# Shifted-window attention block, feed-forward, then a top-six block MLP mix

A Trainium2 kernel in raw Bass, and a series of changes to it. Each change is traced through the code, then its result is given.

Image pairs sit on 128 partitions, 64 channels per half, and stages of normalisation, window attention, feed-forward and block scoring run one after another, each in its own `nc.Block()`. In the last stage the tensor engine gathers the six picked blocks, runs a two-layer MLP, and the vector engine adds the bias into four row tiles of `rec`. Sync stores each tile to `rec_dram` and, once `rec_out[h]` shows both tiles of a half, loads the rows back into `grid`, a view of `xs`, raising `rec_in[h]`. The tensor engine then multiplies `grid` by `ow` into `psb[0]` and `psb[1]`, the vector engine adds each half into `x1`, and sync stores the pair. The semaphores `s["mixed"]` and `s["added"]` pass the two banks back and forth between the tensor and vector engines.

## The inputs

The reference program's inputs, by name, type and shape:

~~~text
x: float32 [32, 64, 32, 32]
L0_conv_qkv_w: float32 [64, 192]
L0_conv_qkv_b: float32 [192]
L0_conv_proj_w: float32 [64, 64]
L0_conv_proj_b: float32 [64]
L0_conv_meta_w1: float32 [2, 128]
L0_conv_meta_b1: float32 [128]
L0_conv_meta_w2: float32 [128, 4]
L0_conv_meta_b2: float32 [4]
L0_conv_tau: float32 [4]
L0_conv_ln1_g: float32 [64]
L0_conv_ln1_b: float32 [64]
L0_conv_ln2_g: float32 [64]
L0_conv_ln2_b: float32 [64]
L0_conv_ffn_w1: float32 [64, 256]
L0_conv_ffn_b1: float32 [256]
L0_conv_ffn_w2: float32 [256, 64]
L0_conv_ffn_b2: float32 [64]
L1_conv_conv_w: float32 [16, 64]
L1_conv_W1: float32 [448, 448]
L1_conv_b1: float32 [448]
L1_conv_W2: float32 [448, 448]
L1_conv_b2: float32 [448]
L1_conv_out_w: float32 [64, 7]
~~~

## The kernel

This version passes the check below. Parts that the changes do not touch are left out, as marked.

~~~python
from contextlib import ExitStack
import numpy as np
import concourse.bass as bass
from concourse import mybir
F32 = mybir.dt.float32
U32 = mybir.dt.uint32
ALU = mybir.AluOpType
ACT = mybir.ActivationFunctionType
X = mybir.AxisListType.X
B, C, H, W = 32, 64, 32, 32
PAIRS = B // 2
PIX = H * W
WS, SHIFT, HEADS = 8, 4, 4
DH = C // HEADS
TOK = WS * WS
UNITS = 2 * PAIRS
COLS = 512
WIN = 8
DUOS = 4 * UNITS
FFN = 4 * C
META = 128
SPAN = 2 * WS - 1
NORM_FLOOR = 1e-18
HALVES = ((0, 64), (64, 128))
ACT_HEADS, POOL_HEADS = range(0, 3), range(3, 4)
EXP_LN = "natural_log_exp_and_others"
BLOCKS = 16
TOP = 6
OC = C // 10 + 1
INDIM = TOP * C + TOK
MT = INDIM // 4
OUTDIM = TOK * OC
def after(eng, sem, count, limit=None):
    if isinstance(count, int):
        if limit is not None:
            count = min(count, limit)
        if count <= 0:
            return
    eng.wait_ge(sem, count)
def there(index, limit):
    return not isinstance(index, int) or 0 <= index < limit
def build(nc, x, qkv_w, proj_w, meta_w1, meta_b1, meta_w2, meta_b2, ffn_w1, ffn_b1, ffn_w2,
          conv_w, mlp_w1, mlp_b1, mlp_w2, mlp_b2, out_w, c_vecs, c_consts, c_rel, c_mask, c_iota,
          rec_dram, bias_dram, out):
    with ExitStack() as whole:
        def sb(stack, name, shape, dt=F32):
            return stack.enter_context(nc.sbuf_tensor(name, shape, dt))
        def ps(stack, name, shape):
            return stack.enter_context(nc.psum_tensor(name, shape, F32))
        def sem(stack, name):
            return stack.enter_context(nc.semaphore(name))
# ... lines 52 to 61 left out
        def columns(a):
            return a.rearrange("c (h w) -> c w h", w=W)
        RING = 6
# ... lines 65 to 73 left out
        def piece(image, windows, r0, c0, wi, t0, t1, w0, w1, x0, x1):
            img = image.rearrange("c (h w) -> c h w", w=W)[:, r0:r0 + t1 - t0, c0:c0 + (w1 - w0) * (x1 - x0)]
            win = windows.rearrange("c (i j y x) -> c i y j x", i=2, j=4, y=WS)[:, wi, t0:t1, w0:w1, x0:x1]
            return img.rearrange("c h (j x) -> c h j x", x=x1 - x0), win
        def group_norm(stage, raw, dst, arrived, rstd_ps):
            n = {k: sem(stage, f"gn1_{k}") for k in
                 ("sum_ps", "sums", "mean", "centred", "square", "sq_ps", "sqsum", "var", "ln", "rstd",
# ... lines 81 to 85 left out
            mean_rows = mean_group[:, C - DH:C + DH]
            def sum_rows(eng, bank, src):
                for e in range(2):
                    for g in range(4):
# ... lines 90 to 92 left out
                return last
            def fold(eng, dst, bank):
                return eng.tensor_reduce(dst, bank[:, 0:128].rearrange("c (h w) -> c w h", w=W), X, ALU.add)
            def place(eng, p, j, factors):
# ... lines 97 to 102 left out
            def tensor(eng, p):
# ... lines 104 to 116 left out
                if there(p, PAIRS):
                    after(eng, n["sqsum"], p + 1)
                    after(eng, n["ln"], p)
                    eng.matmul(var_ps[:, 0:W], spread_image, sqsum[:, p % 4], start=True, stop=True).then_inc(n["var"], 1)
            def vector(eng, p):
                if there(p + 1, PAIRS):
# ... lines 123 to 152 left out
            def pool(eng, p):
                if there(p - 1, PAIRS):
                    after(eng, n["rstd"], 2 * p - 1)
                    place(eng, p - 1, 1, rstd[:, (p - 1) % 4]).then_inc(n["second_half"], 1)
            def run(eng, step, at={}):
                for p in range(-1, PAIRS + 1):
                    step(eng, p)
                    if p in at:
                        at[p](eng)
# ... lines 162 to 178 left out
        with ExitStack() as stage:
# ... lines 180 to 211 left out
            def column(v):
                return v.rearrange("(c a) -> c a", a=1)
# ... lines 214 to 221 left out
            def x_arrives(eng, p):
                eng.wait_ge(x_in[p % RING], 32 * (p // RING + 1))
            n1, gn_run, gn_v, gn_t, gn_a, gn_p = group_norm(stage, raw, xu, x_arrives, [bias_ps, rstd_ps])
            def bias_tensor(pe):
                pe.wait_ge(hid_ready, 1)
                pe.matmul(bias_ps[0:HEADS, 0:SPAN * SPAN], mw2[:, :], hid[:, :], start=True, stop=True)\
                  .then_inc(bias_ps_ready, 1)
# ... lines 229 to 249 left out
            def bias_load(act):
                act.wait_ge(bias_out, 16)
                for lo, hi in HALVES:
                    act.dma_start(bias_q[lo:hi], bias_dram.rearrange("h (q k) -> q h k", k=TOK)).then_inc(bias_in, 16)
            def bias_table(pool):
                pool.wait_ge(bias_in, 32)
# ... lines 256 to 263 left out
            def weights_there(eng):
                eng.wait_ge(w_in, 16 * len(loads))
            WP_READY = 10
            def prepare_tensor(pe):
# ... lines 268 to 273 left out
            with nc.Block() as block:
                @block.sync
                def _(sp):
                    sp.dma_start(consts[:, :], c_consts).then_inc(consts_in, 16)
                    for p in range(PAIRS):
                        after(sp, n1["first_half"], p - RING + 1)
                        after(sp, n1["second_half"], p - RING + 1)
                        for a, (lo, hi) in enumerate(HALVES):
                            sp.dma_start(raw[lo:hi, p % RING], x_pairs[a, :, p]).then_inc(x_in[p % RING], 16)
                @block.scalar
                def _(act):
                    act.preload_act_table_set(EXP_LN)
                    for dst, src in meta_loads:
                        act.dma_start(dst, src).then_inc(meta_in, 16)
                    act.wait_ge(meta_in, 16 * len(meta_loads))
                    bias_scalar(act)
                    act.wait_ge(chain, 4)
                    gn_run(act, gn_a, {2: bias_spread, 5: bias_load})
                @block.gpsimd
                def _(pool):
                    pool.memset(wv[:, :], 0.0).then_inc(zeroed, 1)
                    pool.wait_ge(zeroed, 1)
                    for dst, src in loads:
                        pool.dma_start(dst, src).then_inc(w_in, 16)
                    for k in range(2):
                        pool.memset(vd[k][:, :, :, :, :], 0.0)
                    gn_run(pool, gn_p, {9: bias_table})
                @block.vector
                def _(dve):
                    links = [0]
                    def link(ins):
                        links[0] += 1
                        ins.then_inc(chain, 1)
                        dve.wait_ge(chain, links[0])
                    link(dve.memset(eps[:, 0:1], 1e-5))
                    link(dve.memset(eps[:, 1:2], NORM_FLOOR))
                    dve.wait_ge(consts_in, 16)
                    link(dve.tensor_scalar(mean_image, sum_image, 1.0 / C, None, ALU.mult))
                    link(dve.tensor_scalar(mean_group[:, :], sum_image, 1.0 / (C * H), None, ALU.mult))
                    def prepare(dve):
                        weights_there(dve)
                        link(dve.tensor_scalar(tau_sb[:, :], tau_rows, 0.01, None, ALU.max))
                        link(dve.reciprocal(tau_sb[:, :], tau_sb[:, :]))
                        for h, spread in enumerate((spread_even, spread_odd)):
                            last = dve.tensor_scalar(spread_keys[:, h], spread, tau_sb[:, 0:1], None, ALU.mult)
                        link(last)
                        link(dve.tensor_reduce(small[:, 0:1], pw[:, :], X, ALU.add))
                        link(dve.tensor_scalar(small[:, 1:2], small[:, 0:1], -1.0 / C, None, ALU.mult))
                        link(dve.tensor_scalar(wp[:, :], pw[:, :], small[:, 1:2], None, ALU.add))
                        assert links[0] == WP_READY
                        dve.wait_ge(bp_mean, 1)
                        link(dve.tensor_tensor(bp[:, 0:1], proj_bias, bp_ps[:, 0:1], ALU.subtract))
                        link(dve.tensor_tensor(bp[:, 0:1], bp[:, 0:1], bp_ps[:, 1:2], ALU.add))
                    gn_run(dve, gn_v, {3: prepare})
                @block.tensor
                def _(pe):
                    pe.wait_ge(meta_in, 16 * len(meta_loads))
                    pe.matmul(hid_ps[:, 0:SPAN * SPAN], mw1[:, :], rel[:, :], start=True, stop=True)\
                      .then_inc(hid_ps_ready, 1)
                    pe.wait_ge(chain, 4)
                    bias_tensor(pe)
                    gn_run(pe, gn_t, {3: prepare_tensor})
        forward_loads = [(fw1[lo:hi, a], ffn_w1.rearrange("c (m h) -> c m h", m=2)) for a, (lo, hi) in enumerate(HALVES)]
        forward_loads += [(fw2_in[:, :, :], ffn_w2.rearrange("(m h) c -> h m c", m=2)), (fb1[:, :], ffn_b1)]
        with ExitStack() as stage:
# ... lines 339 to 343 left out
            KEPT = 4
# ... lines 345 to 360 left out
            forward_zero = sem(stage, "forward_zero")
            def rows(n):
                return slice(32 * n, 32 * (n + 1))
            WINDOWS = [(i, m, w) for i in range(2) for m in range(2) for w in range(2)]
# ... lines 365 to 369 left out
            def project_keys(pe, p):
                if there(p, PAIRS):
                    after(pe, s["keys_odd"], 2 * p)
                    project(pe, a_ps, wk, p, "k_ps")
# ... lines 374 to 426 left out
            def turn(pe, p, b):
                if there(p, PAIRS):
# ... lines 429 to 433 left out
                    last.then_inc(s["turned"], 1)
            def mix(pe, p, a):
                if there(p, PAIRS):
                    pe.wait_ge(s["exped"], 8 * p + 4 * a + 4)
                    if a == 0:
                        if there(p + 1, PAIRS):
                            pe.wait_ge(s["queries"], 2 * (p + 1) + 2)
                        else:
                            pe.wait_ge(s["normed"], 2 * (p - 2) + 2)
                    else:
                        pe.wait_ge(s["heads"], 2 * p + 1)
                        if there(p + 2, PAIRS):
                            pe.wait_ge(s["q_out"], 2 * (p + 2) + 2)
                    for i, m, w in WINDOWS:
                        at = 4 * i + 2 * m + w
                        for j in range(2):
                            for hp in range(2):
                                pe.matmul(b_ps[0][rows(2 * j + hp), TOK * at:TOK * (at + 1)], vd[p % 2][:, WIN * j + at, a, hp],
                                          pt[a][2 * hp + j][:, 2 * i + m, TOK * w:TOK * (w + 1)], start=True, stop=True)
                    for j in range(2):
                        for hp in range(2):
                            last = pe.matmul(b_ps[1][rows(2 * j + hp), :], ones, pt[a][2 * hp + j][:, :, :],
                                             start=True, stop=True)
                    last.then_inc(s["mixed"], 1)
            def project_heads(pe, p):
                if there(p, PAIRS):
# ... lines 460 to 505 left out
            def norm_exp(act, p):
                if there(p, PAIRS):
                    act.wait_ge(s["norm_ln"], p + 1)
                    act.activation(rn[:, :], rn[:, :], ACT.Exp, scale=-0.5).then_inc(s["rnorm"], 1)
# ... lines 510 to 525 left out
            def sum_recip(act, p, a):
                if there(p, PAIRS):
                    act.wait_ge(s["mixed"], 2 * p + a + 1)
                    after(act, s["heads"], 2 * p + a)
                    act.activation(rsum[:, :], b_ps[1][:, :], ACT.Ln).then_inc(s["sum_ln"], 1)
# ... lines 531 to 550 left out
            def var_exp(act, p):
                if there(p, PAIRS):
                    act.wait_ge(s["var_ln"], p + 1)
                    act.activation(rv[:, :], rv[:, :], ACT.Exp, scale=-0.5).then_inc(s["rstd"], 1)
# ... lines 555 to 580 left out
            def normalise(dve, p, j):
                if there(p, PAIRS):
                    dve.wait_ge(s["rstd_ps"], p + 1)
                    dve.scalar_tensor_tensor(cc[j][:, :], cc[j][:, :], g1, b_ps[j][:, :], ALU.mult, ALU.mult)\
                       .then_inc(s["normed"], 1)
            def square(pool, p, a, src, dst, arrived, done):
                if there(p, PAIRS):
                    pool.wait_ge(s[arrived], 2 * p + a + 1)
                    after(pool, s["norm_ps"], p)
                    pool.tensor_tensor(dst[a][:, :], src[a][:, :], src[a][:, :], ALU.mult).then_inc(s[done], 1)
            def square_projected(pool, p, j):
                if there(p, PAIRS):
# ... lines 593 to 602 left out
            def skip(pool, p, j):
                if there(p, PAIRS):
                    pool.wait_ge(s["normed"], 2 * p + j + 1)
                    pool.tensor_tensor(cc[j][:, :], xu[:, 2 * p + j], cc[j][:, :], ALU.add).then_inc(s["skipped"], 1)
            STEPS = range(PAIRS + 4)
            def tensor_step(pe, n):
# ... lines 609 to 692 left out
            with nc.Block() as block:
                @block.tensor
                def _(pe):
                    for n in STEPS:
                        tensor_step(pe, n)
                @block.scalar
                def _(act):
                    act.preload_act_table_set(EXP_LN)
                    for n in STEPS:
                        scalar_step(act, n)
                @block.vector
                def _(dve):
                    for n in STEPS:
                        vector_step(dve, n)
                @block.sync
                def _(sp):
                    sp.wait_ge(forward_zero, 1)
                    for dst, src in forward_loads:
                        sp.dma_start(dst, src).then_inc(forward_in, 16)
                @block.gpsimd
                def _(pool):
                    pool.memset(fw1[:, :, :, :], 0.0).then_inc(forward_zero, 1)
                    for n in STEPS:
                        pool_step(pool, n)
        attention.close()
        TURN = 128 + 4
# ... lines 719 to 722 left out
        with ExitStack() as stage:
# ... lines 724 to 726 left out
            FORWARD_LINKS = 6
            SETS = UNITS // 4
# ... lines 729 to 745 left out
            group_rows = mean_group[:, C - DH:C + DH]
            def rows(n):
                return slice(32 * n, 32 * (n + 1))
            def hidden(pe, i, k, half):
                u = 4 * i + k
                if there(u, UNITS):
# ... lines 752 to 766 left out
            def variances(pe, b):
                if there(b, SETS):
# ... lines 769 to 772 left out
                    last.then_inc(s["var_ps"], 1)
            def spread_rstd(pe, b, half):
                if there(b, SETS):
                    pe.wait_ge(s["rstd"], b + 1)
# ... lines 777 to 780 left out
                    last.then_inc(s["rstd_ps"], 1)
            def sum_rows(pe, src):
                for e in range(2):
                    for g in range(4):
# ... lines 785 to 800 left out
            def pair_mean(pe, b, k):
                p = 2 * b + k
                if there(p, PAIRS):
                    pe.wait_ge(s["sums"], p + 1)
                    pe.matmul(n_ps[:, 0:W], spread_image, sums[:, k], start=True, stop=True).then_inc(s["mean"], 1)
            def pair_square_sum(pe, b, k):
                p = 2 * b + k
# ... lines 808 to 858 left out
            def unroll_pieces(j):
                for r0, t0, t1 in ([(SHIFT, 0, 16)], [(16 + SHIFT, 0, 12), (0, 12, 16)])[j]:
                    yield r0, SHIFT, t0, t1, 0, W - SHIFT
                    yield r0, 0, t0, t1, W - SHIFT, W
            def place(dve, b, k):
                u = 4 * b + k
                if there(u, UNITS):
# ... lines 866 to 874 left out
                    last.then_inc(s["placed"], 1)
            def fold(dve, dst):
                return dve.tensor_reduce(dst, n_ps[:, 0:128].rearrange("c (h w) -> c w h", w=W), X, ALU.add)
            def fold_sum(dve, b, k):
# ... lines 879 to 895 left out
            STEPS = range(SETS + 3)
# ... lines 897 to 951 left out
            with nc.Block() as block:
                @block.sync
                def _(sp):
                    for lo, hi in HALVES:
                        sp.dma_start(cw_in[lo:hi, :], conv_w).then_inc(s["w_in"], 16)
                    for p in range(PAIRS):
                        after(sp, s["placed"], 2 * p - 2)
                        for a, (lo, hi) in enumerate(HALVES):
                            sp.dma_start(xr[lo:hi, p % 2], x_pairs[a, :, p]).then_inc(x_back[p % 2], 16)
                @block.gpsimd
                def _(pool):
                    pool.memset(turn[:, :, :], 0.0).then_inc(s["zero"], 1)
                    pool.wait_ge(s["zero"], 1)
                    pool.wait_ge(s["w_in"], 32)
                    pool.tensor_copy(turn[:, :, 0:128], ident.unsqueeze(1).broadcast_to([128, 8, 128]))\
                        .then_inc(s["zero"], 1)
                    for a, (lo, hi) in enumerate(HALVES):
                        pool.wait_ge(s["zero"], 2 + a)
                        pool.tensor_copy(
                            turn[lo:hi, :, 128:TURN].rearrange("c g (b a) -> c g b a", a=2)[:, :, :, a],
                            cw_in[lo:hi, :].rearrange("c (g b) -> c g b", b=2)).then_inc(s["zero"], 1)
                    pool.wait_ge(s["zero"], 4)
                    for p in range(PAIRS):
                        pool.wait_ge(s["centred"], p + 1)
                        after(pool, s["sq_ps"], p - 1)
                        pool.tensor_tensor(square[:, p % 2], xs[:, p], xs[:, p], ALU.mult).then_inc(s["square"], 1)
                @block.vector
                def _(dve):
                    links = [0]
                    def link(ins):
                        links[0] += 1
                        ins.then_inc(s["chain"], 1)
                        dve.wait_ge(s["chain"], links[0])
                    dve.wait_ge(forward_in, 16 * len(forward_loads))
                    link(dve.tensor_reduce(fsum[:, :, 0], fw2_in[:, :, :], X, ALU.add))
                    link(dve.tensor_scalar(fsum[:, :, 1], fsum[:, :, 0], -1.0 / C, None, ALU.mult))
                    link(dve.tensor_tensor(fw2[:, :, :], fw2_in[:, :, :],
                                           fsum[:, :, 1].unsqueeze(2).broadcast_to([128, 2, C]), ALU.add))
                    dve.wait_ge(s["b2_mean"], 1)
                    link(dve.tensor_tensor(fb2[:, :], ffn_bias, c_ps[:, 0:1], ALU.subtract))
                    link(dve.tensor_tensor(fb1s[:, :], fb1[:, :], c_ps[:, 1:3], ALU.add))
                    link(dve.tensor_tensor(b12[:, :], b1, b2, ALU.add))
                    assert links[0] == FORWARD_LINKS
                    for n in STEPS:
                        vector_step(dve, n)
                @block.tensor
                def _(pe):
                    pe.wait_ge(forward_in, 16 * len(forward_loads))
                    pe.matmul(c_ps[:, 0:1], mean_image, ffn_bias, start=True, stop=True)
                    for m in range(2):
                        last = pe.matmul(c_ps[:, m + 1:m + 2], fw1[:, 0, m], b1, start=True, stop=True)
                    last.then_inc(s["b2_mean"], 1)
                    for n in STEPS:
                        tensor_step(pe, n)
                @block.scalar
                def _(act):
                    act.wait_ge(forward_in, 16 * len(forward_loads))
                    act.wait_ge(s["chain"], FORWARD_LINKS)
                    for n in range(SETS + 1):
                        scalar_step(act, n)
        yt = xs[:, :, :].rearrange("c p (g n) -> c p g n", g=8)
        scores = sb(whole, "scores_sb", [128, PAIRS, 8, 2])
        raw_scores = sb(whole, "raw_scores", [128, PAIRS, 8, 2 * 2])
        tail_in = sem(whole, "tail_in")
        tail_zero = sem(whole, "tail_zero")
        w1 = sb(whole, "w1", [128, TOP // 2, INDIM])
        w1s = sb(whole, "w1s", [128, INDIM])
        w2 = sb(whole, "w2", [MT, 4, OUTDIM])
        mb = sb(whole, "mb", [MT, 4])
        mb2r = sb(whole, "mb2r", [128, OUTDIM])
        ow = sb(whole, "ow", [128, 128])
        iota = sb(whole, "iota", [128, TOK])
        PICKS = 32
        r = sb(whole, "r", [128, 2, 64, PICKS])
        st_t = sb(whole, "st_t", [128, 2, 256])
        tail_loads = [(iota[:, :], c_iota),
                      (w1[:, :, :], mlp_w1[0:TOP * C].rearrange("(s k) n -> k s n", k=2 * C)),
                      (w2[:, :, :], mlp_w2.rearrange("(m k) n -> k m n", k=MT)), (mb[:, :], mlp_b1),
                      (mb2r[:, :], mlp_b2.rearrange("(a n) -> a n", a=1).broadcast_to([128, OUTDIM]))]
        for a, (lo, hi) in enumerate(HALVES):
            tail_loads += [(w1s[lo:hi, :], mlp_w1[TOP * C:INDIM]), (ow[OC * a:OC * (a + 1), lo:hi], out_w)]
        with ExitStack() as stage:
            s = {k: sem(stage, "y_" + k) for k in
                 ("var_ps", "ln", "rstd", "scaled_a", "scaled_b", "turned", "turn_copied")}
            ynow = sb(stage, "ynow", [128, 2, PIX])
            rstd = sb(stage, "rstd", [128, PAIRS, W])
            turn_ps = [ps(stage, f"turn_ps{k}", [128, 2, TURN]) for k in range(4)]
            var_ps = ps(stage, "var_ps", [128, COLS])
            POOL_ROWS, VECTOR_ROWS = range(0, 1), range(1, 4)
            def turns(eng, step):
                for p in range(2):
                    step(p, p)
                with eng.Fori(1, PAIRS // 2) as i:
                    step(2 * i, 0)
                    step(2 * i + 1, 1)
            def blocks(k, gp):
                return ynow[:, k, 128 * gp:128 * (gp + 1)]
            def scale(eng, p, k, rows_of_blocks, done):
                after(eng, s["turned"], 4 * (p - 1))
                shape = [128, 4, WS, WS]
                for gy in rows_of_blocks:
                    last = eng.tensor_tensor(
                        ynow[:, k].rearrange("c (y x h w) -> c y x h w", y=4, x=4, h=WS)[:, gy],
                        xs[:, p].rearrange("c (y h x w) -> c y x h w", y=4, x=4, h=WS)[:, gy],
                        rstd[:, p].rearrange("c (x w) -> c x w", x=4).unsqueeze(2).broadcast_to(shape), ALU.mult)
                last.then_inc(s[done], 1)
# ... lines 1058 to 1072 left out
            with nc.Block() as block:
                @block.sync
                def _(sp):
                    sp.wait_ge(tail_zero, 1)
                    for dst, src in tail_loads:
                        sp.dma_start(dst, src).then_inc(tail_in, 16)
                @block.gpsimd
                def _(pool):
                    pool.memset(ow[:, :], 0.0).then_inc(tail_zero, 1)
                    pool.memset(st_t[:, :, :], 0.0)
                    pool.memset(r[:, 0], 0.0)
                    pool.wait_ge(s["rstd"], 1)
                    turns(pool, lambda p, k: scale(pool, p, k, POOL_ROWS, "scaled_a"))
                    pool.memset(r[:, 1], 0.0).then_inc(tail_zero, 1)
                @block.vector
                def _(dve):
                    dve.wait_ge(s["rstd"], 1)
                    turns(dve, lambda p, k: scale(dve, p, k, VECTOR_ROWS, "scaled_b"))
                @block.scalar
                def _(act):
                    act.preload_act_table_set(EXP_LN)
                    every = rstd[:, :, :].rearrange("c p w -> c (p w)")
                    act.wait_ge(s["var_ps"], 1)
                    act.activation(every, var_ps[:, :], ACT.Ln, bias=eps[:, 0:1]).then_inc(s["ln"], 1)
                    act.wait_ge(s["ln"], 1)
                    act.activation(every, every, ACT.Exp, scale=-0.5).then_inc(s["rstd"], 1)
                    turns(act, lambda p, k: scalar_turn(act, p, k))
                @block.tensor
                def _(pe):
                    pe.matmul(var_ps[:, :], spread_image, sqsums[:, :, :].rearrange("c p w -> c (p w)"),
                              start=True, stop=True).then_inc(s["var_ps"], 1)
                    turns(pe, lambda p, k: tensor_turn(pe, p, k))
        with ExitStack() as stage:
            s = {k: sem(stage, "t_" + k) for k in (
                "own", "rows", "exped", "pick", "picked_t", "picked_a", "picked_b", "st_t", "st_copied", "gathered",
                "gathered_copied", "feat_ps", "feat_a", "feat_b", "hid_ps", "hid", "rec_ps", "rec", "mixed",
                "added", "stored")}
            rec_out = [sem(stage, f"rec_out{h}") for h in range(2)]
            rec_in = [sem(stage, f"rec_in{h}") for h in range(2)]
            e = sb(stage, "e", [128, 4, TOK])
            pr, st, cm = (sb(stage, n, [128, 4, TOK]) for n in ("pr", "st", "cm"))
            esum = sb(stage, "esum", [128, 4])
            top = sb(stage, "top", [128, 4, 8])
            tidx = sb(stage, "tidx", [128, 4, 8], U32)
            tidf = sb(stage, "tidf", [128, 4, 8])
            zeros = sb(stage, "zeros", [128, TOK])
            sel = sb(stage, "sel", [128, TOP, 4, TOK])
            picked = [sb(stage, f"picked{k}", [128, 4, 128]) for k in range(2)]
            feat = sb(stage, "feat", [128, TOP // 2, 2, 256])
            hid = sb(stage, "mlp_hid", [MT, 4, COLS])
            rec = r[:, :, :, :].rearrange("c t n x -> c (t n x)")[:, 0:4 * OUTDIM].rearrange("c (t n) -> c t n", t=4)
            grid = yt.rearrange("o p g n -> o p (g n)")
            psb = [ps(stage, f"bank{k}", [128, COLS]) for k in range(8)]
            ROW_TILES = (0, 2, 1, 3)
            def spread_picks(copy, n, t, half, b):
                lo, hi = HALVES[b]
                return copy(
                    r[lo:hi, t, :, 2 * (TOP * b + 3 * half):2 * (TOP * b + 3 * half + 3)]
                    .rearrange("c p (s a) -> c s p a", a=2),
                    psb[n % 2][lo:hi, 0:384].rearrange("c (s p a) -> c s p a", s=3, a=2))
            def spread_feat(copy, n, a):
                lo, hi = HALVES[a]
                src = psb[6 + n % 2][lo:hi, :].rearrange("c (m x) -> c m x", x=PICKS)[:, :, 0:4 * TOP]
                src = src.rearrange("c m (b s q a) -> c m b s q a", b=2, q=2, a=2)
                for q, (q_lo, q_hi) in enumerate(HALVES):
                    last = copy(feat[q_lo:q_hi, :, a, 32 * n:32 * (n + 1)].rearrange("c s (m b) -> c m b s", b=2),
                                src[:, :, :, :, q, a])
                return last
            with nc.Block() as block:
                @block.sync
                def _(sp):
                    for i, t in enumerate(ROW_TILES):
                        sp.wait_ge(s["rec"], i + 1)
                        sp.dma_start(rec_dram[128 * t:128 * (t + 1), :], rec[:, t]).then_inc(rec_out[i // 2], 16)
                        if i % 2 == 0:
                            continue
                        h = i // 2
                        sp.wait_ge(rec_out[h], 32)
                        for a in range(2):
                            rows = slice(256 * a + 128 * h, 256 * a + 128 * (h + 1))
                            sp.dma_start(grid[OC * a:OC * (a + 1), 8 * h:8 * (h + 1)]
                                         .rearrange("o p (g l) -> o (p g) l", l=TOK),
                                         rec_dram[rows].rearrange("r (o l) -> o r l", l=TOK)).then_inc(rec_in[h], 16)
                    out_pairs = out.rearrange("(a p) c h w -> a c p (h w)", a=2)
                    def store(p):
                        sp.wait_ge(s["added"], 2 * p + 2)
                        for a, (lo, hi) in enumerate(HALVES):
                            sp.dma_start(out_pairs[a, :, p], x1[lo:hi, p]).then_inc(s["stored"], 16)
                    store(0)
                    with sp.Fori(1, PAIRS) as p:
                        store(p)
                    sp.wait_ge(s["stored"], 32 * PAIRS)
                @block.vector
                def _(dve):
                    links = [0]
                    def link(ins):
                        links[0] += 1
                        ins.then_inc(s["pick"], 1)
                        dve.wait_ge(s["pick"], links[0])
                    for b, (lo, hi) in enumerate(HALVES):
                        last = dve.tensor_copy(scores[lo:hi], raw_scores[lo:hi, :, :, 2 * b:2 * b + 2])
                    last.then_inc(s["own"], 1)
                    dve.memset(zeros[:, :], 0.0)
                    dve.wait_ge(tail_in, 16 * len(tail_loads))
                    dve.wait_ge(s["exped"], 2)
                    full = [128, 4, TOK]
                    link(dve.tensor_reduce(esum[:, :], e[:, :, :], X, ALU.add))
                    link(dve.reciprocal(esum[:, :], esum[:, :]))
                    link(dve.tensor_tensor(pr[:, :, :], e[:, :, :], esum[:, :].unsqueeze(2).broadcast_to(full), ALU.mult))
# ... lines 1182 to 1198 left out
                    link(dve.tensor_tensor(st[:, :, :], st[:, :, :], pr[:, :, :], ALU.subtract))
                    link(dve.tensor_tensor(st[:, :, :], st[:, :, :], pr[:, :, :], ALU.add))
                    for k in range(TOP):
                        last = dve.scalar_tensor_tensor(sel[:, k].rearrange("c t l -> c (t l)"),
                                                        cm[:, :, :].rearrange("c t l -> c (t l)"), float(k + 1),
                                                        st[:, :, :].rearrange("c t l -> c (t l)"),
                                                        ALU.is_equal, ALU.mult)
                    link(last)
                    assert links[0] == N_PICK
                    dve.wait_ge(tail_zero, 2)
                    for n in range(4):
                        dve.wait_ge(s["picked_t"], n + 1)
                        spread_picks(dve.tensor_copy, n, n // 2, n % 2, 0).then_inc(s["picked_a"], 1)
                    dve.wait_ge(s["st_t"], 1)
                    for b, (lo, hi) in enumerate(HALVES):
                        last = dve.tensor_copy(st_t[lo:hi].rearrange("c a (n b) -> c a n b", b=2)[:, :, :, b],
                                               psb[2][lo:hi, 0:256].rearrange("c (n a) -> c a n", a=2))
                    last.then_inc(s["st_copied"], 1)
                    for n in range(8):
                        dve.wait_ge(s["feat_ps"], n + 1)
                        spread_feat(dve.tensor_copy, n, 0).then_inc(s["feat_a"], 1)
                    for i, t in enumerate(ROW_TILES):
                        dve.wait_ge(s["rec_ps"], i + 1)
                        dve.tensor_tensor(rec[:, t], psb[4 + i][:, 0:OUTDIM], mb2r[:, :], ALU.add).then_inc(s["rec"], 1)
                    def add(p):
                        for half in range(2):
                            dve.wait_ge(s["mixed"], 2 * p + half + 1)
                            v = x1[:, p, COLS * half:COLS * (half + 1)]
                            dve.tensor_tensor(v, v, psb[half][:, :], ALU.add).then_inc(s["added"], 1)
                    add(0)
                    add(1)
                    with dve.Fori(1, PAIRS // 2) as i:
                        add(2 * i)
                        add(2 * i + 1)
                @block.scalar
                def _(act):
                    def copy(dst, src):
                        return act.activation(dst, src, ACT.Copy)
                    act.preload_act_table_set(EXP_LN)
                    for t in range(2):
                        act.wait_ge(s["rows"], t + 1)
                        act.activation(e[:, 2 * t:2 * t + 2], psb[t][:, 0:128].rearrange("c (b l) -> c b l", b=2),
                                       ACT.Exp).then_inc(s["exped"], 1)
                    act.wait_ge(tail_zero, 2)
                    for n in range(4):
                        act.wait_ge(s["picked_t"], n + 1)
                        spread_picks(copy, n, n // 2, n % 2, 1).then_inc(s["picked_b"], 1)
                    def spread(n):
                        act.wait_ge(s["feat_ps"], n + 1)
                        spread_feat(copy, n, 1).then_inc(s["feat_b"], 1)
                    for n in range(8):
                        act.wait_ge(s["gathered"], n + 1)
                        after(act, s["feat_ps"], n - 1)
                        copy(picked[n % 2][:, :, :], psb[4 + n % 2][:, :].rearrange("c (m k) -> c m k", m=4))\
                            .then_inc(s["gathered_copied"], 1)
                        if n >= 1:
                            spread(n - 1)
                    spread(7)
                    for m in range(4):
                        act.wait_ge(s["hid_ps"], m + 1)
                        act.activation(hid[:, m], psb[m][0:MT, :], ACT.Relu, bias=mb[:, m:m + 1]).then_inc(s["hid"], 1)
                @block.tensor
                def _(pe):
                    pe.wait_ge(s["own"], 1)
                    for t in range(2):
                        pe.transpose(psb[t][:, 0:128], scores[:, 8 * t:8 * t + 8].rearrange("c p g a -> c (p g a)"),
                                     ident).then_inc(s["rows"], 1)
                    pe.wait_ge(s["pick"], N_PICK)
                    pe.wait_ge(s["exped"], 2)
                    for n in range(4):
                        t, half = n // 2, n % 2
                        after(pe, s["picked_a"], n - 1)
                        after(pe, s["picked_b"], n - 1)
                        for k in range(3):
                            last = pe.transpose(psb[n % 2][:, 128 * k:128 * (k + 1)],
                                                sel[:, 3 * half + k, 2 * t:2 * t + 2].rearrange("c b l -> c (b l)"),
                                                ident)
                        last.then_inc(s["picked_t"], 1)
                    for t in range(2):
                        last = pe.transpose(psb[2][:, 128 * t:128 * (t + 1)],
                                            st[:, 2 * t:2 * t + 2].rearrange("c b l -> c (b l)"), ident)
                    last.then_inc(s["st_t"], 1)
# ... lines 1281 to 1289 left out
                    def turn_back(n):
# ... lines 1291 to 1293 left out
                        for m in range(4):
                            last = pe.transpose(psb[6 + n % 2][:, 128 * m:128 * (m + 1)], picked[n % 2][:, m], ident)
                        last.then_inc(s["feat_ps"], 1)
                    gather(0)
# ... lines 1298 to 1300 left out
                    turn_back(7)
                    pe.wait_ge(s["feat_a"], 8)
                    pe.wait_ge(s["feat_b"], 8)
                    pe.wait_ge(s["st_copied"], 1)
                    pe.wait_ge(tail_in, 16 * len(tail_loads))
                    for m in range(4):
                        cols = slice(MT * m, MT * (m + 1))
                        for k in range(TOP // 2):
                            pe.matmul(psb[m][0:MT, :], w1[:, k, cols], feat[:, k].rearrange("c a n -> c (a n)"),
                                      start=(k == 0), stop=False)
                        pe.matmul(psb[m][0:MT, :], w1s[:, cols], st_t[:, :, :].rearrange("c a n -> c (a n)"),
                                  start=False, stop=True).then_inc(s["hid_ps"], 1)
                    pe.wait_ge(s["hid"], 4)
                    for i, t in enumerate(ROW_TILES):
                        for m in range(4):
                            last = pe.matmul(psb[4 + i][:, 0:OUTDIM], hid[:, m, 128 * t:128 * (t + 1)], w2[:, m],
                                             start=(m == 0), stop=(m == 3))
                        last.then_inc(s["rec_ps"], 1)
                    def mix(p):
                        for half in range(2):
                            after(pe, s["added"], 2 * p - 1 + half)
                            for y in range(2):
                                blk = grid[:, p].rearrange("o (y x h w) -> o y h x w", y=4, x=4, h=8)[:, 2 * half + y]
                                last = pe.matmul(psb[half][:, 256 * y:256 * (y + 1)], ow[:, :], blk,
                                                 start=True, stop=True)
                            last.then_inc(s["mixed"], 1)
                    for h in range(2):
                        pe.wait_ge(rec_in[h], 32)
                        mix(8 * h)
                        mix(8 * h + 1)
                        with pe.Fori(4 * h + 1, 4 * (h + 1)) as i:
                            mix(2 * i)
                            mix(2 * i + 1)
N_PICK = 13
def shape_constants():
    rows = np.arange(128)
    ident = np.eye(128, dtype=np.float32)
    image = (rows[:, None] // C == rows[None, :] // C).astype(np.float32)
    half, head, copy = rows // DH % 2, rows // 4 % HEADS, rows % 4
    same = (half[:, None] == rows[None, :] // C) & (head[:, None] == rows[None, :] % C // DH) & (copy[:, None] == 0)
    spreads = [same, same & (head[:, None] % 2 == 0), same & (head[:, None] % 2 == 1),
               (half[:, None] == rows[None, :] // C) & (rows[:, None] % DH == 0)]
    spreads = [a.astype(np.float32) for a in spreads]
    part = rows[0:2 * DH]
    sum_heads = ((rows[:, None] // C == part[None, :] // DH)
                 & (rows[:, None] % C // DH == part[None, :] // 4 % HEADS)).astype(np.float32)
    at = np.arange(1 - WS, WS)
    rel = -np.stack(np.meshgrid(at, at, indexing="ij"), 0).reshape(2, -1).astype(np.float32)
    rel = (np.sign(rel) * np.log1p(np.abs(rel))).astype(np.float32)
    mask = np.zeros((128, 2, 2, TOK), np.float32)
    for low in range(2):
        for m in range(2):
            for w in range(2):
                ty, tx = np.arange(TOK) // WS, np.arange(TOK) % WS
                region = 2 * (low & (ty >= WS - SHIFT)) + ((m & w) & (tx >= WS - SHIFT))
                differ = region[:, None] != region[None, :]
                mask[TOK * w:TOK * (w + 1), low, m] = np.where(differ, -100.0, 0.0)
    iota = np.tile(np.arange(TOK, dtype=np.float32), (128, 1))
    return {"c_consts": np.concatenate([ident, image, *spreads, sum_heads], axis=1), "c_rel": rel, "c_mask": mask,
            "c_iota": iota}
_L0 = ["qkv_w", "proj_w", "meta_w1", "meta_b1", "meta_w2", "meta_b2", "ffn_w1", "ffn_b1", "ffn_w2"]
_VECTORS = ["qkv_b", "proj_b", "ln1_g", "ln1_b", "ln2_g", "ln2_b", "ffn_b2", "tau"]
_L1 = ["conv_w", "W1", "b1", "W2", "b2", "out_w"]
_INS = ["x"] + [f"L0_conv_{n}" for n in _L0] + [f"L1_conv_{n}" for n in _L1]
def kernel(**inputs):
# ... lines 1366 to 1372 left out
    tau_rows = np.tile(np.repeat(vectors.pop("tau"), 4), 8)
    vectors = np.concatenate([a.reshape(-1, C) for a in vectors.values()]).T
    vectors = np.ascontiguousarray(np.concatenate([np.tile(vectors, (2, 1)), tau_rows[:, None]], axis=1))
# ... lines 1376 to 1379 left out
    for name, a in (given | {"c_vecs": vectors} | shape_constants()).items():
        arrays[f"in_{name}_dram"] = a
        args.append(nc.dram_tensor(f"in_{name}_dram", a.shape, mybir.dt.from_np(a.dtype), kind="ExternalInput").ap())
    args.append(nc.dram_tensor("rec_scratch", (512, OUTDIM), F32, kind="Internal").ap())
    args.append(nc.dram_tensor("bias_scratch", (HEADS, TOK * TOK), F32, kind="Internal").ap())
    args.append(nc.dram_tensor("out_0_dram", (B, C, H, W), F32, kind="ExternalOutput").ap())
# ... lines 1386 to 1389 left out
~~~

## The check

Each version is built for the chip and then run in the instruction-level simulator with its race detector on. The run must end, and the outputs must be finite and agree with the reference within bounds. A version can fail by a data race (a PSUM bank conflict among them), a semaphore race, a deadlock, NaN or inf, wrong values, a read of memory that it has not written, or a refusal by the build. The simulator fills memory that was never written with NaN and refuses most reads of bytes that still belong to an earlier tile.

## Change 1, to the kernel above

~~~diff
--- before.py
+++ after.py
@@ -1138,6 +1138,15 @@
                     last = copy(feat[q_lo:q_hi, :, a, 32 * n:32 * (n + 1)].rearrange("c s (m b) -> c m b s", b=2),
                                 src[:, :, :, :, q, a])
                 return last
+            def spread_rec(eng, h, a):
+                eng.wait_ge(rec_out[h], 32)
+                rows = rec_dram[256 * a + 128 * h:256 * a + 128 * (h + 1)]
+                for q in range(4):
+                    first = 32 * q + OC * a
+                    src = rows.rearrange("(k q g) (o l) -> q o k g l", k=2, q=4, l=TOK)[q]
+                    dst = grid[first:first + OC, 2 * h:2 * h + 2].rearrange("o k (g l) -> o k g l", l=TOK)
+                    for k in range(2):
+                        eng.dma_start(dst[:, k], src[:, k]).then_inc(rec_in[h], 16)
             with nc.Block() as block:
                 @block.sync
                 def _(sp):
@@ -1316,21 +1325,19 @@
                             last = pe.matmul(psb[4 + i][:, 0:OUTDIM], hid[:, m, 128 * t:128 * (t + 1)], w2[:, m],
                                              start=(m == 0), stop=(m == 3))
                         last.then_inc(s["rec_ps"], 1)
-                    def mix(p):
-                        for half in range(2):
-                            after(pe, s["added"], 2 * p - 1 + half)
-                            for y in range(2):
-                                blk = grid[:, p].rearrange("o (y x h w) -> o y h x w", y=4, x=4, h=8)[:, 2 * half + y]
-                                last = pe.matmul(psb[half][:, 256 * y:256 * (y + 1)], ow[:, :], blk,
-                                                 start=True, stop=True)
-                            last.then_inc(s["mixed"], 1)
-                    for h in range(2):
-                        pe.wait_ge(rec_in[h], 32)
-                        mix(8 * h)
-                        mix(8 * h + 1)
-                        with pe.Fori(4 * h + 1, 4 * (h + 1)) as i:
-                            mix(2 * i)
-                            mix(2 * i + 1)
+                    def mix(k):
+                        for q in range(4):
+                            after(pe, s["added"], 8 * (k - 1) + 2 * q + 2)
+                            rows = slice(32 * q, 32 * q + 2 * OC)
+                            blk = grid[rows, k].rearrange("o (y x h w) -> o y h x w", y=4, x=4, h=8)
+                            for y in range(4):
+                                last = pe.matmul(psb[2 * q + y // 2][:, 256 * (y % 2):256 * (y % 2 + 1)], ow[rows, :],
+                                                 blk[:, y], start=True, stop=True)
+                        last.then_inc(s["mixed"], 1)
+                    for k in range(4):
+                        if k % 2 == 0:
+                            pe.wait_ge(rec_in[k // 2], 256)
+                        mix(k)
 N_PICK = 13
 def shape_constants():
     rows = np.arange(128)
~~~

The change adds a helper `spread_rec` and rewrites `mix` on the tensor engine to process four pairs at a time from row groups 32 partitions apart, filling all eight `psb` banks. Two things are to be checked: whether the DMAs issued on `rec_in[h]` raise it to the 256 that the tensor engine awaits, and whether the counts of `s["mixed"]` and the banks filled match what `add` expects.

`spread_rec` issues four `q` times two `k` DMAs with `then_inc(rec_in[h], 16)`, 128 per call. The diff adds the definition and no call, and unchanged lines cannot hold a new name. So `rec_in[h]` is raised by sync's loop, one DMA per `a in range(2)` for each `h`: 2 x 16 = 32. The tensor engine stands at `pe.wait_ge(rec_in[k // 2], 256)` for k = 0, and 32 stays below 256.

The new `mix(k)` raises `s["mixed"]` once, 4 in all, and fills banks 2q and 2q + 1 from row group `q`. `add(p)` awaits `2 * p + half + 1`, up to 32, and reads only `psb[half]`. That is a second fault, but it lies behind the first, since no `mix` has started.

The vector engine waits in `add(0)` for `s["mixed"]` at 1. Sync has issued its `rec_in` DMAs and waits in `store(0)` for `s["added"]` at 2. The tensor engine waits for `rec_in[0]`, and nothing left can raise it: a deadlock.

Verdict: it deadlocks.

Result: the version deadlocked.

~~~text
DeadlockException: Deadlock detected!
simulate(): machine quiescent with 44 timeline(s) still parked — deadlock:
  core 0 I-10466: parked on SemWait { wait: SyncWait { sync_type: semaphore, id: 223, ant_name: Some("t_added"), wait_mode: sem_ge_imm, wait_value: Some(2), wait_reg: None }, receive_overhead_ns: 0 }
  core 0 I-10600: parked on SemWait { wait: SyncWait { sync_type: semaphore, id: 222, ant_name: Some("t_mixed"), wait_mode: sem_ge_imm, wait_value: Some(1), wait_reg: None }, receive_overhead_ns: 7 }
  core 0 I-10602: parked on DeviceAcquire { device: Engine { engine: DVE, component: WAIT_STAGE }, role: OTHER, parts: DeviceParts { mask: 65535, mode: 0 } }
  core 0 I-10604: parked on DeviceAcquire { device: Engine { engine: DVE, component: WAIT_STAGE }, role: OTHER, parts: DeviceParts { mask: 65535, mode: 0 } }
[cut]
~~~

## Change 2, to the kernel above

This one passes the check and is taken as given; some later changes start from it.

~~~diff
--- before.py
+++ after.py
@@ -1138,6 +1138,15 @@
                     last = copy(feat[q_lo:q_hi, :, a, 32 * n:32 * (n + 1)].rearrange("c s (m b) -> c m b s", b=2),
                                 src[:, :, :, :, q, a])
                 return last
+            def spread_rec(eng, h, a):
+                eng.wait_ge(rec_out[h], 32)
+                rows = rec_dram[256 * a + 128 * h:256 * a + 128 * (h + 1)]
+                for q in range(4):
+                    first = 32 * q + OC * a
+                    src = rows.rearrange("(k q g) (o l) -> q o k g l", k=2, q=4, l=TOK)[q]
+                    dst = grid[first:first + OC, 2 * h:2 * h + 2].rearrange("o k (g l) -> o k g l", l=TOK)
+                    for k in range(2):
+                        eng.dma_start(dst[:, k], src[:, k]).then_inc(rec_in[h], 16)
             with nc.Block() as block:
                 @block.sync
                 def _(sp):
~~~

## Change 3, on top of change 2

~~~diff
--- before.py
+++ after.py
@@ -1121,7 +1121,7 @@
             feat = sb(stage, "feat", [128, TOP // 2, 2, 256])
             hid = sb(stage, "mlp_hid", [MT, 4, COLS])
             rec = r[:, :, :, :].rearrange("c t n x -> c (t n x)")[:, 0:4 * OUTDIM].rearrange("c (t n) -> c t n", t=4)
-            grid = yt.rearrange("o p g n -> o p (g n)")
+            grid = xs[:, 0:4]
             psb = [ps(stage, f"bank{k}", [128, COLS]) for k in range(8)]
             ROW_TILES = (0, 2, 1, 3)
             def spread_picks(copy, n, t, half, b):
@@ -1153,15 +1153,8 @@
                     for i, t in enumerate(ROW_TILES):
                         sp.wait_ge(s["rec"], i + 1)
                         sp.dma_start(rec_dram[128 * t:128 * (t + 1), :], rec[:, t]).then_inc(rec_out[i // 2], 16)
-                        if i % 2 == 0:
-                            continue
-                        h = i // 2
-                        sp.wait_ge(rec_out[h], 32)
-                        for a in range(2):
-                            rows = slice(256 * a + 128 * h, 256 * a + 128 * (h + 1))
-                            sp.dma_start(grid[OC * a:OC * (a + 1), 8 * h:8 * (h + 1)]
-                                         .rearrange("o p (g l) -> o (p g) l", l=TOK),
-                                         rec_dram[rows].rearrange("r (o l) -> o r l", l=TOK)).then_inc(rec_in[h], 16)
+                        if i % 2 == 1:
+                            spread_rec(sp, i // 2, 0)
                     out_pairs = out.rearrange("(a p) c h w -> a c p (h w)", a=2)
                     def store(p):
                         sp.wait_ge(s["added"], 2 * p + 2)
@@ -1229,16 +1222,11 @@
                     for i, t in enumerate(ROW_TILES):
                         dve.wait_ge(s["rec_ps"], i + 1)
                         dve.tensor_tensor(rec[:, t], psb[4 + i][:, 0:OUTDIM], mb2r[:, :], ALU.add).then_inc(s["rec"], 1)
-                    def add(p):
+                    for p in range(PAIRS):
                         for half in range(2):
-                            dve.wait_ge(s["mixed"], 2 * p + half + 1)
+                            dve.wait_ge(s["mixed"], p // 4 + 1)
                             v = x1[:, p, COLS * half:COLS * (half + 1)]
-                            dve.tensor_tensor(v, v, psb[half][:, :], ALU.add).then_inc(s["added"], 1)
-                    add(0)
-                    add(1)
-                    with dve.Fori(1, PAIRS // 2) as i:
-                        add(2 * i)
-                        add(2 * i + 1)
+                            dve.tensor_tensor(v, v, psb[2 * (p % 4) + half][:, :], ALU.add).then_inc(s["added"], 1)
                 @block.scalar
                 def _(act):
                     def copy(dst, src):
@@ -1266,6 +1254,8 @@
                     for m in range(4):
                         act.wait_ge(s["hid_ps"], m + 1)
                         act.activation(hid[:, m], psb[m][0:MT, :], ACT.Relu, bias=mb[:, m:m + 1]).then_inc(s["hid"], 1)
+                    for h in range(2):
+                        spread_rec(act, h, 1)
                 @block.tensor
                 def _(pe):
                     pe.wait_ge(s["own"], 1)
@@ -1325,21 +1315,20 @@
                             last = pe.matmul(psb[4 + i][:, 0:OUTDIM], hid[:, m, 128 * t:128 * (t + 1)], w2[:, m],
                                              start=(m == 0), stop=(m == 3))
                         last.then_inc(s["rec_ps"], 1)
-                    def mix(p):
-                        for half in range(2):
-                            after(pe, s["added"], 2 * p - 1 + half)
-                            for y in range(2):
-                                blk = grid[:, p].rearrange("o (y x h w) -> o y h x w", y=4, x=4, h=8)[:, 2 * half + y]
-                                last = pe.matmul(psb[half][:, 256 * y:256 * (y + 1)], ow[:, :], blk,
-                                                 start=True, stop=True)
-                            last.then_inc(s["mixed"], 1)
-                    for h in range(2):
-                        pe.wait_ge(rec_in[h], 32)
-                        mix(8 * h)
-                        mix(8 * h + 1)
-                        with pe.Fori(4 * h + 1, 4 * (h + 1)) as i:
-                            mix(2 * i)
-                            mix(2 * i + 1)
+                    def mix(k):
+                        for q in range(4):
+                            after(pe, s["added"], 8 * (k - 1) + 2 * q + 2)
+                            rows = slice(32 * q, 32 * q + 2 * OC)
+                            blk = grid[rows, k].rearrange("o (y x h w) -> o y h x w", y=4, x=4, h=8)
+                            for y in range(4):
+                                last = pe.matmul(psb[2 * q + y // 2][:, 256 * (y % 2):256 * (y % 2 + 1)], ow[rows, :],
+                                                 blk[:, y], start=True, stop=True)
+                        last.then_inc(s["mixed"], 1)
+                    pe.wait_ge(s["rec"], len(ROW_TILES))
+                    for k in range(4):
+                        if k % 2 == 0:
+                            pe.wait_ge(rec_in[k // 2], 256)
+                        mix(k)
 N_PICK = 13
 def shape_constants():
     rows = np.arange(128)
~~~

The change places the reconstructed rows in four partition groups of `xs[:, 0:4]` through `spread_rec` on two queues, and has `mix` and the vector additions work on four pairs at a time. Two things are to be checked: whether `ow[rows, :]` holds `out_w` in each of the four row groups, and whether `rec_in[h]` reaches 256 only once all rows for that half have landed.

`pool.memset(ow[:, :], 0.0)` clears all 128 partitions, and `tail_loads` then writes `ow[OC * a:OC * (a + 1), lo:hi]` for a = 0 and 1. With `OC` = 7 that is partitions 0 to 13. `mix` takes `rows = slice(32 * q, 32 * q + 2 * OC)`: 0-13, 32-45, 64-77 and 96-109. The last three groups of `ow` still hold zeros, so `psb[2]` to `psb[7]` receive zero products.

On `rec_in[h]`, each `spread_rec` call issues 4 x 2 DMAs of 16, which is 128. Sync calls it with a = 0 and the scalar engine with a = 1, so 256 is the sum of all 16 DMAs and needs every one complete. Each call first waits for `rec_out[h]` at 32, both stored tiles of the half. This place holds.

The vector engine adds `psb[2 * (p % 4) + half]` to `x1`. For the 12 pairs whose p % 4 is not 0 it adds zero, and `store` writes those images without their reconstructed part: wrong values.

Verdict: it gives wrong values.

Result: the version gave wrong values.

~~~text
output 0 (32, 64, 32, 32): relative error 8.122e-01 (under 2e-2 is asked for); farthest at (25, 13, 6, 11): 1.0003883838653564 for -52.218318939208984
~~~

## Change 4, on top of change 2

~~~diff
--- before.py
+++ after.py
@@ -1029,7 +1029,8 @@
                       (w2[:, :, :], mlp_w2.rearrange("(m k) n -> k m n", k=MT)), (mb[:, :], mlp_b1),
                       (mb2r[:, :], mlp_b2.rearrange("(a n) -> a n", a=1).broadcast_to([128, OUTDIM]))]
         for a, (lo, hi) in enumerate(HALVES):
-            tail_loads += [(w1s[lo:hi, :], mlp_w1[TOP * C:INDIM]), (ow[OC * a:OC * (a + 1), lo:hi], out_w)]
+            tail_loads += [(w1s[lo:hi, :], mlp_w1[TOP * C:INDIM])]
+            tail_loads += [(ow[32 * q + OC * a:32 * q + OC * (a + 1), lo:hi], out_w) for q in range(4)]
         with ExitStack() as stage:
             s = {k: sem(stage, "y_" + k) for k in
                  ("var_ps", "ln", "rstd", "scaled_a", "scaled_b", "turned", "turn_copied")}
@@ -1121,7 +1122,7 @@
             feat = sb(stage, "feat", [128, TOP // 2, 2, 256])
             hid = sb(stage, "mlp_hid", [MT, 4, COLS])
             rec = r[:, :, :, :].rearrange("c t n x -> c (t n x)")[:, 0:4 * OUTDIM].rearrange("c (t n) -> c t n", t=4)
-            grid = yt.rearrange("o p g n -> o p (g n)")
+            grid = xs[:, 0:4]
             psb = [ps(stage, f"bank{k}", [128, COLS]) for k in range(8)]
             ROW_TILES = (0, 2, 1, 3)
             def spread_picks(copy, n, t, half, b):
@@ -1153,15 +1154,8 @@
                     for i, t in enumerate(ROW_TILES):
                         sp.wait_ge(s["rec"], i + 1)
                         sp.dma_start(rec_dram[128 * t:128 * (t + 1), :], rec[:, t]).then_inc(rec_out[i // 2], 16)
-                        if i % 2 == 0:
-                            continue
-                        h = i // 2
-                        sp.wait_ge(rec_out[h], 32)
-                        for a in range(2):
-                            rows = slice(256 * a + 128 * h, 256 * a + 128 * (h + 1))
-                            sp.dma_start(grid[OC * a:OC * (a + 1), 8 * h:8 * (h + 1)]
-                                         .rearrange("o p (g l) -> o (p g) l", l=TOK),
-                                         rec_dram[rows].rearrange("r (o l) -> o r l", l=TOK)).then_inc(rec_in[h], 16)
+                        if i % 2 == 1:
+                            spread_rec(sp, i // 2, 0)
                     out_pairs = out.rearrange("(a p) c h w -> a c p (h w)", a=2)
                     def store(p):
                         sp.wait_ge(s["added"], 2 * p + 2)
@@ -1229,16 +1223,11 @@
                     for i, t in enumerate(ROW_TILES):
                         dve.wait_ge(s["rec_ps"], i + 1)
                         dve.tensor_tensor(rec[:, t], psb[4 + i][:, 0:OUTDIM], mb2r[:, :], ALU.add).then_inc(s["rec"], 1)
-                    def add(p):
+                    for p in range(PAIRS):
                         for half in range(2):
-                            dve.wait_ge(s["mixed"], 2 * p + half + 1)
+                            dve.wait_ge(s["mixed"], p // 4 + 1)
                             v = x1[:, p, COLS * half:COLS * (half + 1)]
-                            dve.tensor_tensor(v, v, psb[half][:, :], ALU.add).then_inc(s["added"], 1)
-                    add(0)
-                    add(1)
-                    with dve.Fori(1, PAIRS // 2) as i:
-                        add(2 * i)
-                        add(2 * i + 1)
+                            dve.tensor_tensor(v, v, psb[2 * (p % 4) + half][:, :], ALU.add).then_inc(s["added"], 1)
                 @block.scalar
                 def _(act):
                     def copy(dst, src):
@@ -1266,6 +1255,8 @@
                     for m in range(4):
                         act.wait_ge(s["hid_ps"], m + 1)
                         act.activation(hid[:, m], psb[m][0:MT, :], ACT.Relu, bias=mb[:, m:m + 1]).then_inc(s["hid"], 1)
+                    for h in range(2):
+                        spread_rec(act, h, 1)
                 @block.tensor
                 def _(pe):
                     pe.wait_ge(s["own"], 1)
@@ -1325,21 +1316,20 @@
                             last = pe.matmul(psb[4 + i][:, 0:OUTDIM], hid[:, m, 128 * t:128 * (t + 1)], w2[:, m],
                                              start=(m == 0), stop=(m == 3))
                         last.then_inc(s["rec_ps"], 1)
-                    def mix(p):
-                        for half in range(2):
-                            after(pe, s["added"], 2 * p - 1 + half)
-                            for y in range(2):
-                                blk = grid[:, p].rearrange("o (y x h w) -> o y h x w", y=4, x=4, h=8)[:, 2 * half + y]
-                                last = pe.matmul(psb[half][:, 256 * y:256 * (y + 1)], ow[:, :], blk,
-                                                 start=True, stop=True)
-                            last.then_inc(s["mixed"], 1)
-                    for h in range(2):
-                        pe.wait_ge(rec_in[h], 32)
-                        mix(8 * h)
-                        mix(8 * h + 1)
-                        with pe.Fori(4 * h + 1, 4 * (h + 1)) as i:
-                            mix(2 * i)
-                            mix(2 * i + 1)
+                    def mix(k):
+                        for q in range(4):
+                            after(pe, s["added"], 8 * (k - 1) + 2 * q + 2)
+                            rows = slice(32 * q, 32 * q + 2 * OC)
+                            blk = grid[rows, k].rearrange("o (y x h w) -> o y h x w", y=4, x=4, h=8)
+                            for y in range(4):
+                                last = pe.matmul(psb[2 * q + y // 2][:, 256 * (y % 2):256 * (y % 2 + 1)], ow[rows, :],
+                                                 blk[:, y], start=True, stop=True)
+                        last.then_inc(s["mixed"], 1)
+                    pe.wait_ge(s["rec"], len(ROW_TILES))
+                    for k in range(4):
+                        if k % 2 == 0:
+                            pe.wait_ge(rec_in[k // 2], 256)
+                        mix(k)
 N_PICK = 13
 def shape_constants():
     rows = np.arange(128)
~~~

The change loads `out_w` into four row groups of `ow`, spreads the reconstructed rows over matching partitions of `xs[:, 0:4]` from two queues, and mixes and adds four pairs at a time. Two things are to be checked: whether each pair's rows, `psb` banks and `s["added"]` thresholds agree across engines, and whether every earlier read of `xs` and the `psb` banks finishes before they are overwritten.

Row 64k + 16q + g of a half goes to partitions 32q + 7a onward, slot 2h + k of `grid`, and belongs to pair 8h + 4k + q. `mix(k)` multiplies partitions 32q to 32q + 13 of slot k by the `out_w` copy on those partitions, into `psb[2q]` and `psb[2q + 1]`: pair 4k + q. The vector loop reads `psb[2 * (p % 4) + half]` after `s["mixed"]` reaches p // 4 + 1. The threshold `8 * (k - 1) + 2 * q + 2` counts every addition through pair 4(k - 1) + q, the banks' last reader. These agree.

Banks 0 to 3 were read for `hid`, awaited at 4; banks 4 to 7 for `rec`, awaited at 4. Writes to `xs` follow `rec_out[h]`, hence `s["rec"]` and `s["rec_ps"]`. Those matmuls follow `gather` in program order, and the TensorE page of the Trainium skill says matmuls complete in that order. Vector's `scale` reads precede its `rec` additions in a FIFO queue; gpsimd's precede the memset bringing `tail_zero` to 2, which vector awaits. Scalar's earlier instructions precede its `hid` activations in its FIFO queue, and the `rec_ps` matmuls await those. Both places hold.

Verdict: it passes the check.

Result: the version passed the check.

## Change 5, on top of change 4

~~~diff
--- before.py
+++ after.py
@@ -1223,11 +1223,16 @@
                     for i, t in enumerate(ROW_TILES):
                         dve.wait_ge(s["rec_ps"], i + 1)
                         dve.tensor_tensor(rec[:, t], psb[4 + i][:, 0:OUTDIM], mb2r[:, :], ALU.add).then_inc(s["rec"], 1)
-                    for p in range(PAIRS):
+                    def add(p):
                         for half in range(2):
-                            dve.wait_ge(s["mixed"], p // 4 + 1)
+                            dve.wait_ge(s["mixed"], 2 * p + half + 1)
                             v = x1[:, p, COLS * half:COLS * (half + 1)]
-                            dve.tensor_tensor(v, v, psb[2 * (p % 4) + half][:, :], ALU.add).then_inc(s["added"], 1)
+                            dve.tensor_tensor(v, v, psb[half][:, :], ALU.add).then_inc(s["added"], 1)
+                    add(0)
+                    add(1)
+                    with dve.Fori(1, PAIRS // 2) as i:
+                        add(2 * i)
+                        add(2 * i + 1)
                 @block.scalar
                 def _(act):
                     def copy(dst, src):
~~~

The change restores the vector engine's `add`, which takes each pair from `psb[0]` and `psb[1]` and loops with `Fori`, while the tensor engine keeps its four-pair `mix`. Two things are to be checked: whether `s["mixed"]` reaches every value that `add` awaits, and whether `psb[half]` holds the product for pair `p` when `add(p)` reads it.

`mix(k)` ends in one `last.then_inc(s["mixed"], 1)` and runs for k = 0 to 3, so `s["mixed"]` gains one per four pairs, 4 in all. `add(p)` awaits `2 * p + half + 1`: 1 and 2 for pair 0, and up to 32. In `mix(0)` every threshold on `s["added"]` is zero or negative, so it runs and brings `s["mixed"]` to 1. `add(0)` passes half 0, brings `s["added"]` to 1 and waits for 2 at half 1.

`mix(0)` leaves pair 0 in `psb[0]` and `psb[1]`, but pair 1 in `psb[2]` and `psb[3]`, so `add(1)` would read the wrong product from `psb[half]`. That second fault is not met, because `add(0)` never ends.

`mix(1)` opens at q = 0 with `after(pe, s["added"], 8 * (k - 1) + 2 * q + 2)`, a wait for 2. The second increment of `s["added"]` sits behind vector's wait for `s["mixed"]` at 2, which comes only at the end of `mix(1)`. Sync's `store(0)` waits for `s["added"]` at 2 as well. The circle is closed.

Verdict: it deadlocks.

Result: the version deadlocked.

~~~text
DeadlockException: Deadlock detected!
simulate(): machine quiescent with 43 timeline(s) still parked — deadlock:
  core 0 I-10484: parked on SemWait { wait: SyncWait { sync_type: semaphore, id: 223, ant_name: Some("t_added"), wait_mode: sem_ge_imm, wait_value: Some(2), wait_reg: None }, receive_overhead_ns: 0 }
  core 0 I-10620: parked on SemWait { wait: SyncWait { sync_type: semaphore, id: 222, ant_name: Some("t_mixed"), wait_mode: sem_ge_imm, wait_value: Some(2), wait_reg: None }, receive_overhead_ns: 7 }
  core 0 I-10622: parked on DeviceAcquire { device: Engine { engine: DVE, component: WAIT_STAGE }, role: OTHER, parts: DeviceParts { mask: 65535, mode: 0 } }
  core 0 I-10624: parked on DeviceAcquire { device: Engine { engine: DVE, component: WAIT_STAGE }, role: OTHER, parts: DeviceParts { mask: 65535, mode: 0 } }
[cut]
~~~

## Change 6, on top of change 4

~~~diff
--- before.py
+++ after.py
@@ -1029,8 +1029,7 @@
                       (w2[:, :, :], mlp_w2.rearrange("(m k) n -> k m n", k=MT)), (mb[:, :], mlp_b1),
                       (mb2r[:, :], mlp_b2.rearrange("(a n) -> a n", a=1).broadcast_to([128, OUTDIM]))]
         for a, (lo, hi) in enumerate(HALVES):
-            tail_loads += [(w1s[lo:hi, :], mlp_w1[TOP * C:INDIM])]
-            tail_loads += [(ow[32 * q + OC * a:32 * q + OC * (a + 1), lo:hi], out_w) for q in range(4)]
+            tail_loads += [(w1s[lo:hi, :], mlp_w1[TOP * C:INDIM]), (ow[OC * a:OC * (a + 1), lo:hi], out_w)]
         with ExitStack() as stage:
             s = {k: sem(stage, "y_" + k) for k in
                  ("var_ps", "ln", "rstd", "scaled_a", "scaled_b", "turned", "turn_copied")}
@@ -1122,7 +1121,7 @@
             feat = sb(stage, "feat", [128, TOP // 2, 2, 256])
             hid = sb(stage, "mlp_hid", [MT, 4, COLS])
             rec = r[:, :, :, :].rearrange("c t n x -> c (t n x)")[:, 0:4 * OUTDIM].rearrange("c (t n) -> c t n", t=4)
-            grid = xs[:, 0:4]
+            grid = yt.rearrange("o p g n -> o p (g n)")
             psb = [ps(stage, f"bank{k}", [128, COLS]) for k in range(8)]
             ROW_TILES = (0, 2, 1, 3)
             def spread_picks(copy, n, t, half, b):
@@ -1223,11 +1222,16 @@
                     for i, t in enumerate(ROW_TILES):
                         dve.wait_ge(s["rec_ps"], i + 1)
                         dve.tensor_tensor(rec[:, t], psb[4 + i][:, 0:OUTDIM], mb2r[:, :], ALU.add).then_inc(s["rec"], 1)
-                    for p in range(PAIRS):
+                    def add(p):
                         for half in range(2):
-                            dve.wait_ge(s["mixed"], p // 4 + 1)
+                            dve.wait_ge(s["mixed"], 2 * p + half + 1)
                             v = x1[:, p, COLS * half:COLS * (half + 1)]
-                            dve.tensor_tensor(v, v, psb[2 * (p % 4) + half][:, :], ALU.add).then_inc(s["added"], 1)
+                            dve.tensor_tensor(v, v, psb[half][:, :], ALU.add).then_inc(s["added"], 1)
+                    add(0)
+                    add(1)
+                    with dve.Fori(1, PAIRS // 2) as i:
+                        add(2 * i)
+                        add(2 * i + 1)
                 @block.scalar
                 def _(act):
                     def copy(dst, src):
@@ -1255,8 +1259,6 @@
                     for m in range(4):
                         act.wait_ge(s["hid_ps"], m + 1)
                         act.activation(hid[:, m], psb[m][0:MT, :], ACT.Relu, bias=mb[:, m:m + 1]).then_inc(s["hid"], 1)
-                    for h in range(2):
-                        spread_rec(act, h, 1)
                 @block.tensor
                 def _(pe):
                     pe.wait_ge(s["own"], 1)
@@ -1325,7 +1327,6 @@
                                 last = pe.matmul(psb[2 * q + y // 2][:, 256 * (y % 2):256 * (y % 2 + 1)], ow[rows, :],
                                                  blk[:, y], start=True, stop=True)
                         last.then_inc(s["mixed"], 1)
-                    pe.wait_ge(s["rec"], len(ROW_TILES))
                     for k in range(4):
                         if k % 2 == 0:
                             pe.wait_ge(rec_in[k // 2], 256)
~~~

The change restores the single `ow` load, the full `grid` view and the per-pair `add`, removes the scalar engine's `spread_rec` calls and the tensor engine's wait on `s["rec"]`, and keeps the four-pair `mix`. Two things are to be checked: whether `rec_in[h]` reaches the 256 that the tensor engine awaits, and whether `s["mixed"]` reaches every value that `add` awaits.

Sync calls `spread_rec(sp, i // 2, 0)`, which issues 4 x 2 DMAs of 16 on `rec_in[h]`: 128. The calls with a = 1 were the two scalar-engine lines that the diff deletes, and they supplied the other 128. The tensor engine meets `pe.wait_ge(rec_in[k // 2], 256)` before `mix(0)`, and `rec_in[0]` stops at 128.

`s["mixed"]` gains one per `mix(k)`, 4 in all, while `add` awaits `2 * p + half + 1`, up to 32. That is a second fault. Others are the `ow` groups from partition 32 up, which stay zero, and banks 6 and 7, where removing the `s["rec"]` wait leaves vector's reads unordered with the writes of `mix(0)`. All lie behind the first wait, since `mix(0)` never begins.

With `s["mixed"]` at 0, the vector engine waits in `add(0)` for 1. Sync, its `rec_in` DMAs all issued, waits in `store(0)` for `s["added"]` at 2, which only `add(0)` can supply. The tensor engine waits on `rec_in[0]` with no increment left to come: a deadlock.

Verdict: it deadlocks.

Result: the version deadlocked.

~~~text
DeadlockException: Deadlock detected!
simulate(): machine quiescent with 44 timeline(s) still parked — deadlock:
  core 0 I-10478: parked on SemWait { wait: SyncWait { sync_type: semaphore, id: 223, ant_name: Some("t_added"), wait_mode: sem_ge_imm, wait_value: Some(2), wait_reg: None }, receive_overhead_ns: 0 }
  core 0 I-10612: parked on SemWait { wait: SyncWait { sync_type: semaphore, id: 222, ant_name: Some("t_mixed"), wait_mode: sem_ge_imm, wait_value: Some(1), wait_reg: None }, receive_overhead_ns: 7 }
  core 0 I-10614: parked on DeviceAcquire { device: Engine { engine: DVE, component: WAIT_STAGE }, role: OTHER, parts: DeviceParts { mask: 65535, mode: 0 } }
  core 0 I-10616: parked on DeviceAcquire { device: Engine { engine: DVE, component: WAIT_STAGE }, role: OTHER, parts: DeviceParts { mask: 65535, mode: 0 } }
[cut]
~~~
